# Node phase: table stores and the destination load redistributed over the sync, gpsimd and scalar DMA queues

A Trainium2 kernel in raw Bass, reviewed for correctness before it was run.

## The reference

~~~python
import numpy as np
import jax
import jax.numpy as jnp
def _softmax(x, axis=-1):
    return jax.nn.softmax(x, axis=axis)
def _gelu(x):
    return jax.nn.gelu(x, approximate=True)
def _silu(x):
    return jax.nn.silu(x)
def _sigmoid(x):
    return jax.nn.sigmoid(x)
def _layernorm(x, axis=-1, eps=1e-05):
    m = jnp.mean(x, axis=axis, keepdims=True)
    v = jnp.var(x, axis=axis, keepdims=True)
    return (x - m) / jnp.sqrt(v + eps)
def _scatter_add(tgt, idx, src, axis=0):
    return tgt.at[idx].add(src)
def _segment_sum(src, seg, n):
    return jax.ops.segment_sum(src, seg, n)
kernel_name = 'mk_gnn_resnorm_d1_gnn_r8_328efe'
def setup_inputs(seed: int=0):
    np.random.seed(seed)
    _w = jnp.asarray
    def _rec_inputs():
        import jax
        import jax.numpy as jnp
        _gk = jax.random.key(seed)
        x = -0.000202 + 1 * jax.random.normal(jax.random.fold_in(_gk, 1), (12500, 128), jnp.float32)
        src = jax.random.randint(jax.random.fold_in(_gk, 2), (400000,), 0, 12500, jnp.int32)
        dst = jax.random.randint(jax.random.fold_in(_gk, 3), (400000,), 0, 12500, jnp.int32)
        _o = jnp.argsort(dst, stable=True)
        src = src[_o]
        dst = dst[_o]
        edge_attr_64 = 0.000189758 + 1.00013 * jax.random.normal(jax.random.fold_in(_gk, 11), (400000, 64), jnp.float32)
        return (x, src, dst, edge_attr_64)
    x, src, dst, edge_attr_64 = _rec_inputs()
    def _L0_gnn_setup():
        import jax, jax.numpy as jnp
        import numpy as np
        N_NODES = 6250
        N_EDGES = 100000
        NODE_DIM = 128
        EDGE_DIM = 64
        HID = 64
        LN_EPS = 1e-05
        def _mlp2(h, W1, b1, W2, b2):
            return jax.nn.silu(h @ W1 + b1) @ W2 + b2
        key = jax.random.key(seed)
        ks = jax.random.split(key, 24)
        s = 0.05
        def rn(k, shape):
            return jax.random.normal(k, shape, dtype=jnp.float32) * s
        inp = {'x': jax.random.normal(ks[0], (N_NODES, NODE_DIM), dtype=jnp.float32), 'edge_index': jax.random.randint(ks[1], (2, N_EDGES), 0, N_NODES, dtype=jnp.int32), 'edge_attr': jax.random.normal(ks[2], (N_EDGES, EDGE_DIM), dtype=jnp.float32), 'node_W1': rn(ks[3], (NODE_DIM, HID)), 'node_b1': jnp.zeros((HID,), jnp.float32), 'node_W2': rn(ks[4], (HID, HID)), 'node_b2': jnp.zeros((HID,), jnp.float32), 'edge_W1': rn(ks[5], (EDGE_DIM, HID)), 'edge_b1': jnp.zeros((HID,), jnp.float32), 'edge_W2': rn(ks[6], (HID, HID)), 'edge_b2': jnp.zeros((HID,), jnp.float32), 'msg_W1': rn(ks[7], (3 * HID, HID)), 'msg_b1': jnp.zeros((HID,), jnp.float32), 'msg_W2': rn(ks[8], (HID, HID)), 'msg_b2': jnp.zeros((HID,), jnp.float32), 'upd_W1': rn(ks[9], (NODE_DIM + HID, HID)), 'upd_b1': jnp.zeros((HID,), jnp.float32), 'upd_W2': rn(ks[10], (HID, NODE_DIM)), 'upd_b2': jnp.zeros((NODE_DIM,), jnp.float32), 'ln_g': jnp.ones((NODE_DIM,), jnp.float32), 'ln_b': jnp.zeros((NODE_DIM,), jnp.float32)}
        return inp
    _L0_gnn_all = _L0_gnn_setup()
    _L0_gnn_in = {k: v for k, v in _L0_gnn_all.items() if k in ('node_W1', 'node_b1', 'node_W2', 'node_b2', 'edge_W1', 'edge_b1', 'edge_W2', 'edge_b2', 'msg_W1', 'msg_b1', 'msg_W2', 'msg_b2', 'upd_W1', 'upd_b1', 'upd_W2', 'upd_b2', 'ln_g', 'ln_b')}
    del _L0_gnn_all
    return {'x': x, 'src': src, 'dst': dst, 'edge_attr_64': edge_attr_64, 'L0_gnn_node_W1': _L0_gnn_in['node_W1'], 'L0_gnn_node_b1': _L0_gnn_in['node_b1'], 'L0_gnn_node_W2': _L0_gnn_in['node_W2'], 'L0_gnn_node_b2': _L0_gnn_in['node_b2'], 'L0_gnn_edge_W1': _L0_gnn_in['edge_W1'], 'L0_gnn_edge_b1': _L0_gnn_in['edge_b1'], 'L0_gnn_edge_W2': _L0_gnn_in['edge_W2'], 'L0_gnn_edge_b2': _L0_gnn_in['edge_b2'], 'L0_gnn_msg_W1': _L0_gnn_in['msg_W1'], 'L0_gnn_msg_b1': _L0_gnn_in['msg_b1'], 'L0_gnn_msg_W2': _L0_gnn_in['msg_W2'], 'L0_gnn_msg_b2': _L0_gnn_in['msg_b2'], 'L0_gnn_upd_W1': _L0_gnn_in['upd_W1'], 'L0_gnn_upd_b1': _L0_gnn_in['upd_b1'], 'L0_gnn_upd_W2': _L0_gnn_in['upd_W2'], 'L0_gnn_upd_b2': _L0_gnn_in['upd_b2'], 'L0_gnn_ln_g': _L0_gnn_in['ln_g'], 'L0_gnn_ln_b': _L0_gnn_in['ln_b']}
def reference(x, src, dst, edge_attr_64, L0_gnn_node_W1, L0_gnn_node_b1, L0_gnn_node_W2, L0_gnn_node_b2, L0_gnn_edge_W1, L0_gnn_edge_b1, L0_gnn_edge_W2, L0_gnn_edge_b2, L0_gnn_msg_W1, L0_gnn_msg_b1, L0_gnn_msg_W2, L0_gnn_msg_b2, L0_gnn_upd_W1, L0_gnn_upd_b1, L0_gnn_upd_W2, L0_gnn_upd_b2, L0_gnn_ln_g, L0_gnn_ln_b):
    import jax
    import jax.numpy as jnp
    def _L0_gnn_ref(x, edge_index, edge_attr, node_W1, node_b1, node_W2, node_b2, edge_W1, edge_b1, edge_W2, edge_b2, msg_W1, msg_b1, msg_W2, msg_b2, upd_W1, upd_b1, upd_W2, upd_b2, ln_g, ln_b):
        import jax, jax.numpy as jnp
        import numpy as np
        N_NODES = 6250
        N_EDGES = 100000
        NODE_DIM = 128
        EDGE_DIM = 64
        HID = 64
        LN_EPS = 1e-05
        def _mlp2(h, W1, b1, W2, b2):
            return jax.nn.silu(h @ W1 + b1) @ W2 + b2
        num_nodes = x.shape[0]
        src = edge_index[0]
        dst = edge_index[1]
        h_nodes = _mlp2(x, node_W1, node_b1, node_W2, node_b2)
        h_edges = _mlp2(edge_attr, edge_W1, edge_b1, edge_W2, edge_b2)
        msg_in = jnp.concatenate([h_nodes[dst], h_nodes[src], h_edges], axis=-1)
        msgs = _mlp2(msg_in, msg_W1, msg_b1, msg_W2, msg_b2)
        agg_sum = jax.ops.segment_sum(msgs, dst, num_segments=num_nodes)
        counts = jax.ops.segment_sum(jnp.ones((msgs.shape[0],), msgs.dtype), dst, num_segments=num_nodes)
        agg = agg_sum / jnp.maximum(counts, 1.0)[:, None]
        upd = _mlp2(jnp.concatenate([x, agg], axis=-1), upd_W1, upd_b1, upd_W2, upd_b2)
        out = x + upd
        mu = jnp.mean(out, axis=-1, keepdims=True)
        var = jnp.mean(jnp.square(out - mu), axis=-1, keepdims=True)
        out = (out - mu) * jax.lax.rsqrt(var + LN_EPS) * ln_g + ln_b
        return out
    edge_index = jnp.stack([src, dst])
    x = _layernorm(x + _L0_gnn_ref(x, edge_index, edge_attr_64, L0_gnn_node_W1, L0_gnn_node_b1, L0_gnn_node_W2, L0_gnn_node_b2, L0_gnn_edge_W1, L0_gnn_edge_b1, L0_gnn_edge_W2, L0_gnn_edge_b2, L0_gnn_msg_W1, L0_gnn_msg_b1, L0_gnn_msg_W2, L0_gnn_msg_b2, L0_gnn_upd_W1, L0_gnn_upd_b1, L0_gnn_upd_W2, L0_gnn_upd_b2, L0_gnn_ln_g, L0_gnn_ln_b), axis=-1)
    return x
_drawn_inputs = setup_inputs
def setup_inputs(seed=0):
    import zlib
    import numpy as np
    out = dict(_drawn_inputs(seed))
    spreads = {'L0_gnn_node_b1': (0.0, 2.0),
     'L0_gnn_node_b2': (0.0, 2.0),
     'L0_gnn_edge_b1': (0.0, 2.0),
     'L0_gnn_edge_b2': (0.0, 2.0),
     'L0_gnn_msg_b1': (0.0, 2.0),
     'L0_gnn_msg_b2': (0.0, 2.0),
     'L0_gnn_upd_b1': (0.0, 2.0),
     'L0_gnn_upd_b2': (0.0, 2.0),
     'L0_gnn_ln_g': (1.0, 0.2),
     'L0_gnn_ln_b': (0.0, 0.1)}
    factors = {'edge_attr_64': 8.0,
     'L0_gnn_node_W1': 8.0,
     'L0_gnn_node_W2': 8.0,
     'L0_gnn_edge_W1': 8.0,
     'L0_gnn_edge_W2': 8.0,
     'L0_gnn_msg_W1': 8.0,
     'L0_gnn_msg_W2': 8.0}
    for name, (base, spread) in spreads.items():
        noise = np.random.default_rng([zlib.crc32(name.encode()), seed]).standard_normal(out[name].shape)
        drawn = base * np.exp(spread * noise) if base else spread * noise
        out[name] = jnp.asarray(drawn.astype(out[name].dtype))
    for name, factor in factors.items():
        out[name] = (out[name] * factor).astype(out[name].dtype)
    return out
~~~

## The kernel before

This version passed the check below.

Parts that the change does not touch are left out, as marked.

~~~python
import numpy as np
import concourse.bass as bass
import concourse.mybir as mybir
from contextlib import ExitStack
F32, I32 = mybir.dt.float32, mybir.dt.int32
ALU, ACT, AX = mybir.AluOpType, mybir.ActivationFunctionType, mybir.AxisListType
ds = bass.ds
P = 128
H = 64
D = 128
W = 64
TILES = 5
UE = TILES * P
HALF = UE // 2
ROUND = 25
CHUNKS = [5, 4, 4, 4, 4, 4]
SLOT_AT = [0, 5]
RING = 5
HOTS = 3
BRING = 9
BLAG = BRING - 1
LEAD = 5
GN = 500
GJ = 4
GP = GN // GJ
NB = 512
EPS = 1e-5
SPECIAL = [2, 5, 8, 11, 14, 17, 20, 23]
COLS = dict(vector=53, scalar=75)
COLBUF = 4
LEADIN = 4
HALF_AT = 13
LIST_AT = (21, 8)
LOAD = 32
AT = dict(load=0, ready=0, count=1, mean=2, up=3, hidden=4, down=5, sum=6, norm1=7, affine=8, sum2=9, norm2=10,
          store=15, stored=17)
BANK = 512
# ... lines 38 to 40 left out
def program(nc, a, out, stack):
    def sb(name, shape, dt):
        return stack.enter_context(nc.sbuf_tensor(name, shape, dt))
    def ps(name, shape, dt=F32):
        return stack.enter_context(nc.psum_tensor(name, shape, dt))
    def sem(name):
        return stack.enter_context(nc.semaphore(name))
    N = a["x"].shape[0]
    E = a["edgeT"].shape[1]
    UNITS = E // UE
    GROUPS = N // GN
    ROUNDS = UNITS // ROUND
    WINDOWS = -(-N // W)
    NPAD = N + W
    assert UNITS * UE == E and ROUNDS * ROUND == UNITS and GROUPS * GN == N and ROUNDS == GROUPS
    assert sum(CHUNKS) == ROUND and LEAD + max(AT.values()) < ROUND
    PAIRS = -(-N // (2 * NB))
    whole = N // (2 * NB)
    left = N - whole * 2 * NB
    assert PAIRS == whole + 1 and 0 < left <= NB and left % GJ == 0
    pair_of = [(k * 2 * NB, 2, NB) for k in range(whole)] + [(whole * 2 * NB, 1, left)]
    a_table = nc.dram_tensor("a_table", (NPAD, H), F32, kind="Internal").ap()
    b_table = nc.dram_tensor("b_table", (N, H), F32, kind="Internal").ap()
    agg = sb("agg", [P, NPAD], F32)
    dst = sb("dst", [P, E // P], I32)
    shared = sb("shared", [P, N], F32)
    nT, upper = shared[0:H, :], shared[H:P, :]
# ... lines 68 to 106 left out
    XR = 4
    SR = 3
    xT = [work[:, k * 2 * NB:(k + 1) * 2 * NB] for k in range(XR)]
    n1 = [comb[:, 0, 0:NB], comb[:, 1, 0:NB], b_ring[:, 0:2, :, :].rearrange("p s t n -> p (s t n)")[:, 0:NB]]
    to_ab = sb("to_ab", [P, SR, 2, 2 * GJ, H], F32)
    pad = sb("pad", [W, H], F32)
    rows = e_ring[0:1, :, :].rearrange("p s c -> p (s c)")
# ... lines 114 to 123 left out
    def piece_of_work(k, rows, shape=None):
        t = work[0:rows, k * BANK:(k + 1) * BANK]
        return t.rearrange("p (j n) -> p j n", n=D) if shape else t[:, 0:GN]
    u_xT = piece_of_work(0, D)
    u_x = piece_of_work(1, GP, True)
    mean = piece_of_work(3, H + 1)
    u_hid = piece_of_work(4, H + 1)
    y = piece_of_work(5, GP, True)
    o = piece_of_work(7, GP, True)
    stats = sb("stats", [GP, GJ, 6], F32)
    mv = sb("mv", [GP, GJ, 2], F32)
    rstd = sb("rstd", [GP, GJ], F32)
    var = sb("var", [GP, GJ], F32)
    half = sb("half", [GP, GJ], F32)
    bits = sb("bits", [GP, GJ], I32)
    p_hid = ps("p_hid", [P, 2, BANK])
    p_pre = ps("p_pre", [P, 2, BANK])
    p_sum = ps("p_sum", [P, 2, BANK])
    p_last = ps("p_last", [P, BANK])
    p_up, p_inv, p_down = p_last[0:H, 0:GN], p_last[0:H, 0:GN], p_last[0:GP, :]
    z = p_down.rearrange("p (j n) -> p j n", n=D)
    p_const = ps("p_const", [P, BANK])
    p_iota, p_row = p_const[:, 0:W], p_const[H:P, W:W + 1]
    p_ab = [p_pre[:, :, :], p_sum[:, :, :]]
    p_w, p_a, p_u, p_flag = p_last[:, 0:2 * H], p_last[:, 2 * H:3 * H], p_last[0:H + 1, 3 * H:5 * H], p_last[0:1, 400:401]
    spans = [(k, min(BANK, UNITS - k), bank) for k, bank in zip(range(0, UNITS, BANK), (p_const, p_last))]
    assert spans[-1][0] + spans[-1][1] == UNITS
    CUT = BANK // 4
    pieces = [(k + at, min(CUT, c - at), at, bank) for k, c, bank in spans for at in range(0, c, CUT)]
    ends = sb("ends", [P, 2, len(pieces)], F32)
    s_wx = sem("x_layer_in")
    s_bx = sem("x_bias_in")
    s_wf = sem("first_fold_in")
    s_w = sem("weights_in")
    s_bias = sem("biases_in")
    s_dst = sem("dst_in")
    s_src = sem("src_in")
    s_x = [sem(f"x_in{i}") for i in range(XR)]
    s_const = sem("constants")
    s_pool = sem("pool_constants")
    s_fold = sem("folded")
    s_fcopy = sem("folded_copied")
    s_h = sem("hidden_psum")
    s_n1 = sem("hidden_done")
    s_ab = sem("ab_psum")
    s_abc = sem("ab_copied")
    s_sta = [sem(f"a_stored{i}") for i in range(SR)]
    s_stb = [sem(f"b_stored{i}") for i in range(SR)]
    s_pad = sem("pad_stored")
    s_sf = sem("start_float")
    s_ends = sem("piece_ends")
    s_local = sem("local_dst")
    s_sp = sem("start_spread")
    s_v = sem("vector_chain")
    s_bad = sem("bad_sum")
    s_flag = sem("flag_done")
    e_in = [sem(f"e_in{i}") for i in range(2)]
    d_in = [sem(f"dst_row_in{i}") for i in range(2)]
    a_in = [sem(f"a_in{i}") for i in range(RING)]
    b_in = [sem(f"b_in{i}") for i in range(BRING)]
    list_in = [sem(f"column_list_in{i}") for i in range(2)]
    lead_in = sem("first_columns_in")
    s_nt = sem("nodes_kept")
    col_ok = dict(vector=sem("columns_by_vector"), scalar=sem("columns_by_scalar"))
    second_mm = sem("second_mm")
    hid_mm = sem("hid_mm")
    hid_ok = sem("hid_ok")
    hot_ok = sem("hot_ok")
    pre_mm = sem("pre_mm")
    msg_ok = sem("msg_ok")
    sum_mm = sem("sum_mm")
    sum_ok = sem("sum_ok")
    marks = {str(e.engine): sem(f"mark{n}") for n, e in enumerate((nc.sync, nc.gpsimd, nc.tensor, nc.scalar, nc.vector))}
    gen = {n: sem("gen_" + n) for n in ("in", "b", "hid_mm", "hid", "pre_mm", "pre", "msg", "hot", "sum", "done", "v")}
    bias_loads = [(vecs[:, 0:1], a["node_b2"].unsqueeze(1)), (vecs[:, 1:2], a["edge_b2"].unsqueeze(1)),
                  (b_m1[:, :], a["msg_b1"].unsqueeze(0))]
    first_fold = [(n2T[:, :], a["node_W2T"]), (wm1[:, :, :], a["msg_W1"].rearrange("(w k) n -> k w n", k=H))]
    fold_loads = [(e2T[:, :], a["edge_W2T"]), (m2T[:, :], a["msg_W2T"]), (u1g[:, :], a["upd_W1"][D:D + H, :]),
                  (vecs[:, 2:3], a["msg_b2"].unsqueeze(1))]
    def by(who, units):
        return COLS[who] * len(SPECIAL) * units // ROUND
    assert sum(COLS.values()) == P and len(SPECIAL) % COLBUF == 0
    assert all(by(who, k + 1) - by(who, k) <= LOAD for who in COLS for k in range(ROUND))
    EARLY = BLAG
    FIRST = EARLY * TILES
    later_loads = [
        (w_e1[0:H, 0:H], a["edge_W1"]), (w_e1[H:P, H:P], a["edge_W1"]),
        (b_e1[0:H, :], a["edge_b1"].unsqueeze(1)), (b_e1[H:P, :], a["edge_b1"].unsqueeze(1)),
        (w_ux[:, :], a["upd_W1"][0:D, :]), (b_u1[:, :], a["upd_b1"].unsqueeze(1)),
        (w_u2[0:H, :], a["upd_W2"]), (w_u2[H:H + 1, :], a["upd_b2"].unsqueeze(0)),
        (ln_g[:, :], a["ln_g"].partition_broadcast(P)), (ln_b[:, :], a["ln_b"].partition_broadcast(P)),
    ]
    s_w2 = sem("later_weights_in")
    s_ux = sem("up_x_in")
    s_uc = sem("up_sums_ready")
    s_un = sem("up_counts_psum")
    s_um = sem("up_mean")
    s_uu = sem("up_hidden_psum")
    s_uh = sem("up_hidden")
    s_ud = sem("up_psum")
    s_uv = sem("up_vector_chain")
    s_uo = sem("up_result")
    s_out = sem("out_stored")
    def stores(k, which):
        return len([n for n in range(k) if n % SR == which])
    def table_rows(table, k):
        first, gs, n = pair_of[k]
        return table[first:first + gs * n, :].rearrange("(g p j) n -> p g (j n)", g=gs, j=GJ)
    def staged(k, which):
        _, gs, n = pair_of[k]
        return to_ab[0:n // GJ, k % SR, which, 0:gs * GJ, :].rearrange("p (g j) n -> p g (j n)", j=GJ)
    def sync_nodes(eng):
        LAG = 3
        eng.dma_start(w_n1[:, :], a["node_W1"]).then_inc(s_wx, 16)
        for k in range(PAIRS + LAG):
            if k < PAIRS:
                first, gs, n = pair_of[k]
                if k >= XR:
                    eng.wait_ge(s_h, k - XR + 1)
                eng.dma_start(xT[k % XR][:, 0:gs * n], a["xT"][:, first:first + gs * n]).then_inc(s_x[k % XR], 16)
            if k == 0:
                for rows in (slice(0, H), slice(H, P)):
                    eng.dma_start(b_n1[rows, :], a["node_b1"].unsqueeze(1)).then_inc(s_bx, 16)
            if k == 1:
                for to, of in bias_loads:
                    eng.dma_start(to, of).then_inc(s_bias, 16)
            if k == 4:
                eng.dma_start(src[:, 0:FIRST], a["src"][:, 0:FIRST]).then_inc(s_src, 16)
            if k >= LAG:
                g = k - LAG
                eng.wait_ge(s_abc, g + 1)
                eng.dma_start(table_rows(b_table, g), staged(g, 1)).then_inc(s_stb[g % SR], 16)
        eng.dma_start(src[:, FIRST:], a["src"][:, FIRST:]).then_inc(s_src, 16)
    def a_table_stored(eng):
        for i in range(SR):
            eng.wait_ge(s_sta[i], 16 * stores(PAIRS, i))
        eng.wait_ge(s_pad, 16)
    def pool_nodes(eng):
        eng.iota(iota[:, :], [[1, W]], base=0, channel_multiplier=0,
                 allow_small_or_imprecise_dtypes=True).then_inc(s_pool, 1)
        eng.iota(iota_p[:, :], [[0, 1]], base=-H, channel_multiplier=1,
                 allow_small_or_imprecise_dtypes=True).then_inc(s_pool, 1)
        eng.memset(pad[:, :], 0.0).then_inc(s_pool, 1)
        eng.iota(must[:, ROUND + LEAD:], [[GN, ROUNDS - 1], [0, ROUND]], base=GN, channel_multiplier=0,
                 allow_small_or_imprecise_dtypes=True).then_inc(s_pool, 1)
        eng.memset(agg[0:H + 1, :], 0.0).then_inc(s_pool, 1)
        eng.wait_ge(s_pool, 3)
        eng.dma_start(a_table[N:NPAD, :], pad[:, :]).then_inc(s_pad, 16)
        for k in range(PAIRS):
            eng.wait_ge(s_abc, k + 1)
            eng.dma_start(table_rows(a_table, k), staged(k, 0)).then_inc(s_sta[k % SR], 16)
        for i in range(SR):
            eng.wait_ge(s_stb[i], 16 * stores(PAIRS, i))
    def scalar_nodes(eng):
        for to, of in first_fold:
            eng.dma_start(to, of).then_inc(s_wf, 16)
        eng.wait_ge(s_bx, 32)
        for k in range(PAIRS):
            if k < PAIRS:
                _, gs, n = pair_of[k]
                eng.wait_ge(s_h, k + 1)
                if k >= SR:
                    eng.wait_ge(s_ab, k - SR + 1)
                eng.activation(n1[k % SR][0:gs * H, 0:n].rearrange("k (j p) -> k j p", j=GJ),
                               p_hid[0:gs * H, k % 2, 0:n].rearrange("k (p j) -> k j p", j=GJ),
                               ACT.Silu, bias=b_n1[0:gs * H, :]).then_inc(s_n1, 1)
                first, _, _ = pair_of[k]
                for g in range(gs):
                    last = eng.activation(nT[:, first + g * n:first + (g + 1) * n], p_hid[g * H:(g + 1) * H, k % 2, 0:n],
                                          ACT.Silu, bias=b_n1[g * H:(g + 1) * H, :])
                last.then_inc(s_nt, 1)
            if k < len(fold_loads):
                to, of = fold_loads[k]
                eng.dma_start(to, of).then_inc(s_w, 16)
            if k == 5:
                eng.dma_start(dst[:, :], a["dst"]).then_inc(s_dst, 16)
        for to, of in later_loads:
            eng.dma_start(to, of).then_inc(s_w2, 16)
    def tensor_nodes(eng):
        mm = eng.matmul
        def node_hidden(k):
            _, gs, n = pair_of[k]
            eng.wait_ge(s_x[k % XR], 16 * (k // XR + 1))
            if k >= 2:
                eng.wait_ge(s_nt, k - 1)
            for g in range(gs):
                last = mm(p_hid[g * H:(g + 1) * H, k % 2, 0:n], w_n1[:, :], xT[k % XR][:, g * n:(g + 1) * n],
                          start=True, stop=True)
            last.then_inc(s_h, 1)
        def node_tables(k):
            _, gs, n = pair_of[k]
            eng.wait_ge(s_n1, k + 1)
            if k >= 2:
                eng.wait_ge(s_abc, k - 1)
            rows = n // GJ
            for j in range(GJ):
                for g in range(gs):
                    last = mm(p_ab[k % 2][0:rows, g, j * 2 * H:(j + 1) * 2 * H],
                              n1[k % SR][g * H:(g + 1) * H, j * rows:(j + 1) * rows], w_ab[g * H:(g + 1) * H, :],
                              start=True, stop=True)
            last.then_inc(s_ab, 1)
        eng.wait_ge(s_wx, 16)
        node_hidden(0)
        eng.wait_ge(s_wf, 16 * len(first_fold))
        mm(p_w[0:H, :], n2T[:, :], wm1[:, 0:2, :], start=True, stop=True)
        mm(p_w[H:P, :], n2T[:, :], wm1[:, 0:2, :], start=True, stop=True)
        eng.wait_ge(s_bias, 16 * len(bias_loads))
        eng.wait_ge(s_const, 1)
        for k, part in enumerate((0, 0, 1)):
            mm(p_a, vecs[:, part:part + 1].to_broadcast([H, P]), wm1[:, k, :], start=k == 0, stop=False)
        mm(p_a, ones[0:1, :], b_m1[:, :], start=False, stop=True).then_inc(s_fold, 1)
        node_hidden(1)
        eng.wait_ge(s_fcopy, 2)
        for k in range(PAIRS):
            if 0 < k < PAIRS - 1:
                node_hidden(k + 1)
            node_tables(k)
            if k == 5:
                eng.wait_ge(s_w, 16 * len(fold_loads))
                mm(p_u[0:H, 0:H], m2T[:, :], u1g[:, :], start=True, stop=True)
                mm(p_u[H:H + 1, 0:H], vecs[:, 2:3], u1g[:, :], start=True, stop=True)
                mm(p_u[0:H, H:2 * H], e2T[:, :], wm1[:, 2, :], start=True, stop=True).then_inc(s_fold, 1)
            if k == STARTS_AT:
                eng.wait_ge(s_sf, 1)
                eng.wait_ge(s_fcopy, 4)
                for at, c, bank in spans:
                    last = mm(bank[:, 0:c], ones[0:1, :], startf[:, at:at + c], start=True, stop=True)
                last.then_inc(s_sp, 1)
        eng.wait_ge(s_v, 8)
        mm(p_flag, bad[:, 2:3], ones[:, 0:1], start=True, stop=True).then_inc(s_bad, 1)
        eng.wait_ge(s_abc, PAIRS)
    STARTS_AT = 9
    def local(a0, a1):
        return dst[:, a0:a1].bitcast(F32)
    def vector_nodes(eng):
        eng.memset(ones[:, :], 1.0).then_inc(s_const, 1)
        eng.memset(must[:, 0:ROUND + LEAD], 0.0)
        eng.memset(b_ab[:, 1, :], 0.0)
        eng.memset(of_count[0:H, :], 0.0)
        eng.memset(of_count[H:H + 1, :], 1.0)
        eng.memset(w_e1[0:H, H:P], 0.0)
        eng.memset(w_e1[H:P, 0:H], 0.0).then_inc(s_const, 1)
        eng.memset(msg[:, :, :, H:H + 1], 1.0).then_inc(s_const, 1)
        eng.wait_ge(s_fold, 1)
        eng.tensor_copy(w_ab[:, :], p_w).then_inc(s_fcopy, 1)
        eng.tensor_copy(b_ab[:, 0, :], p_a).then_inc(s_fcopy, 1)
        def late_fold():
            eng.wait_ge(s_fold, 2)
            eng.tensor_copy(w_ug[:, :], p_u[:, 0:H]).then_inc(s_fcopy, 1)
            eng.tensor_copy(wa_ring[0:H, :, :], p_u[0:H, H:2 * H].unsqueeze(1).to_broadcast([H, RING, H])).then_inc(s_fcopy, 1)
        def window_starts():
            eng.wait_ge(s_dst, 16)
            first = dst[0:1, :].rearrange("p (u t) -> p u t", t=TILES)[:, :, 0]
            eng.tensor_copy(win_start[:, :], first).then_inc(s_v, 1)
            eng.tensor_copy(startf[:, :], first).then_inc(s_sf, 1)
        def window_spread():
            eng.wait_ge(s_sp, 1)
            for at, c, bank in spans:
                last = eng.tensor_copy(win_from[:, at:at + c], bank[H:P, 0:c])
        def constants():
            eng.wait_ge(s_pool, 2)
            eng.wait_ge(s_local, len(pieces))
            eng.tensor_scalar(ident[:, 0:W], iota[:, :], float(-H), iota_p[:, :], ALU.add, ALU.is_equal)
            eng.tensor_scalar(ident[:, W:P], iota[:, :], iota_p[:, :], None, ALU.is_equal)
            eng.tensor_copy(p_iota, iota[:, :])
            eng.tensor_copy(p_row, iota_p[H:P, :]).then_inc(s_const, 1)
        def local_dst(piece):
            at0, c, at, bank = pieces[piece]
            def step():
                def view(t):
                    return t.rearrange("p (u t) -> p u t", t=TILES)
                eng.wait_ge(s_v, 1)
                eng.wait_ge(s_sf, 1)
                eng.tensor_tensor(view(local(at0 * TILES, (at0 + c) * TILES)), view(dst[:, at0 * TILES:(at0 + c) * TILES]),
                                  bank[:, at:at + c].unsqueeze(2).to_broadcast([P, c, TILES]),
                                  ALU.subtract).then_inc(s_local, 1)
            return step
        def schedule():
            eng.wait_ge(s_pool, 4)
            eng.wait_ge(s_v, 3)
            eng.tensor_tensor(ahead[:, :], startf[:, :], must[:, 0:UNITS], ALU.subtract).then_inc(s_v, 1)
            eng.wait_ge(s_v, 4)
            eng.tensor_reduce(behind[:, 0:1], ahead[:, :], AX.X, ALU.min).then_inc(s_v, 1)
            eng.wait_ge(s_v, 5)
            eng.tensor_scalar(behind[:, 1:2], behind[:, 0:1], 0.0, None, ALU.is_lt).then_inc(s_v, 1)
        def marks_of_bad():
            eng.wait_ge(s_v, 6)
            eng.tensor_scalar(bad[:, 0:1], spread[:, 0:1], float(W), None, ALU.is_ge)
            eng.tensor_scalar(bad[:, 1:2], spread[:, 1:2], 0.0, None, ALU.is_lt).then_inc(s_v, 1)
            eng.wait_ge(s_v, 7)
            eng.tensor_tensor(bad[:, 2:3], bad[:, 0:1], bad[:, 1:2], ALU.add).then_inc(s_v, 1)
        def piece_end(which, op, piece):
            at0, c, _, _ = pieces[piece]
            def step():
                eng.wait_ge(s_local, piece + 1)
                eng.tensor_reduce(ends[:, which, piece:piece + 1], local(at0 * TILES, (at0 + c) * TILES), AX.X, op)\
                   .then_inc(s_ends, 1)
            return step
        def both_ends():
            eng.wait_ge(s_ends, 2 * len(pieces))
            eng.tensor_reduce(spread[:, 0:1], ends[:, 0, :], AX.X, ALU.max).then_inc(s_v, 1)
            eng.tensor_reduce(spread[:, 1:2], ends[:, 1, :], AX.X, ALU.min).then_inc(s_v, 1)
        steps = [local_dst(n) for n in range(len(pieces))]
        steps += [piece_end(0, ALU.max, n) for n in range(len(pieces))]
        steps += [piece_end(1, ALU.min, n) for n in range(len(pieces))]
        beside = {5: [late_fold], STARTS_AT - 1: [window_starts], STARTS_AT: [window_spread], STARTS_AT + 1: steps[0:2]}
        for k in range(PAIRS):
            _, gs, n = pair_of[k]
            s = k % SR
            eng.wait_ge(s_ab, k + 1)
            if k == 0:
                eng.wait_ge(s_fcopy, 2)
            if k >= SR:
                eng.wait_ge(s_sta[s], 16 * stores(k, s))
                eng.wait_ge(s_stb[s], 16 * stores(k, s))
            rows, parts = n // GJ, gs * GJ
            eng.tensor_tensor(to_ab[0:rows, s, :, 0:parts, :].rearrange("p t q n -> p q t n"),
                              p_ab[k % 2][0:rows, 0:gs, :].rearrange("p g (j t n) -> p (g j) t n", j=GJ, t=2),
                              b_ab[0:rows, :, :].unsqueeze(1).to_broadcast([rows, parts, 2, H]), ALU.add).then_inc(s_abc, 1)
            for step in beside.get(k, []):
                step()
        for step in steps[2:] + [both_ends, schedule, marks_of_bad, constants]:
            step()
        eng.memset(u_hid[H:H + 1, :], 1.0)
        eng.wait_ge(s_bad, 1)
        eng.tensor_copy(flags[:, 0:1], p_flag)
        eng.tensor_tensor(flags[:, 1:2], p_flag, behind[:, 1:2], ALU.add).then_inc(s_flag, 1)
    def wait_alone(eng, s, value):
        eng.wait_ge(s, value)
        eng.sem_inc(marks[str(eng.engine)], 1)
    def window_start(eng, u):
        _, (start,) = nc.values_load_multi_w_load_instructions(
            win_start[0:1, ds(u, 1)], engines=[eng.engine], min_val=0, max_val=N - 1,
            skip_runtime_bounds_check_because="an edge's destination is a node")
        return start
    def chunk_of(i):
        c = next(c for c in range(len(CHUNKS)) if i < sum(CHUNKS[:c + 1]))
        return c, i - sum(CHUNKS[:c])
    def spot(i):
        c, at = chunk_of(i)
        return SLOT_AT[c % 2] + at
    def chunk_value(r, c, each):
        return each * ((len(CHUNKS) // 2) * r + c // 2 + 1)
    def b_slot(i):
        return i % BLAG if i < ROUND - 1 else BLAG
    def gathered(i):
        return [k for k in range(TILES) if not (i in SPECIAL and k == TILES - 1)]
    def b_value(r, i):
        each = [16 * len(gathered(j)) for j in range(ROUND) if b_slot(j) == b_slot(i)]
        so_far = [16 * len(gathered(j)) for j in range(i + 1) if b_slot(j) == b_slot(i)]
        return sum(each) * r + sum(so_far)
    def cols_value(who, r, i):
        k = SPECIAL.index(i)
        chunks = next(c for c in range(i + LEADIN) if by(who, c) >= COLS[who] * (k + 1))
        return r * ROUND + chunks
    def copied_columns(eng, who, copy, chunk):
        first, last = by(who, chunk), by(who, chunk + 1)
        _, nodes = nc.values_load_multi_w_load_instructions(
            lists[who][:, chunk, 0:last - first], engines=[eng.engine], min_val=0, max_val=N - 1,
            skip_runtime_bounds_check_because="an edge's source is a node")
        of = [nT[:, ds(node, 1)] for node in nodes]
        for j in range(last - first):
            if j % 3 == 0:
                for ap in of[j:j + 3]:
                    eng.lower_ap(ap)
            special, at = divmod(first + j, COLS[who])
            at += COLS["vector"] if who == "scalar" else 0
            end = copy(colbuf[:, special % COLBUF, at:at + 1], of[j])
        return end
    def a_value(r, i):
        return 16 * ((ROUND // RING) * r + i // RING + 1)
    def choose(eng, first, body, general, steps, last=None):
        eng.wait_ge(s_flag, 1)
        outside = eng.value_load(flags[0:1, 0:1], min_val=0, max_val=2 * P)
        off_schedule = eng.value_load(flags[0:1, 1:2], min_val=0, max_val=2 * P + 1)
        with eng.If(off_schedule == 0):
            first(eng)
            body(eng, 0, None, {})
            with eng.Fori(0, GROUPS - 1) as g:
                body(eng, g + 1, g, {LEAD + at: step for at, step in steps.items()})
            if last:
                last(eng)
            for at in sorted(steps):
                steps[at](eng, GROUPS - 1, None)
        with eng.Else():
            with eng.If(outside == 0):
                first(eng)
                with eng.Fori(0, ROUNDS) as r:
                    body(eng, r, None, {})
                if last:
                    last(eng)
            with eng.Else():
                general(eng)
            with eng.Fori(0, GROUPS) as g:
                for at in sorted(steps):
                    steps[at](eng, g, None)
    def second_layer(eng, k, i):
        return eng.matmul(p_pre[:, i % 2, k * H:(k + 1) * H], comb[:, i % 2, k * P:(k + 1) * P],
                          wa_ring[:, i % RING, :], start=k == 0, stop=False)
    def source_term(eng, i, slot):
        n = len(gathered(i))
        last = eng.matmul(p_pre[:, i % 2, 0:n * H], ident[:, :],
                          b_ring[:, slot, 0:n, :].rearrange("p k n -> p (k n)"), start=False, stop=n == TILES)
        if i in SPECIAL:
            last = eng.matmul(p_pre[:, i % 2, n * H:(n + 1) * H], colbuf[:, SPECIAL.index(i) % COLBUF, :],
                              w_ab[0:H, H:2 * H], start=False, stop=True)
        return last
    def window_sums(eng, i):
        for k in range(TILES):
            last = eng.matmul(p_sum[0:H + 1, i % 2, 0:W], msg[:, i % 2, k, :],
                              hot_ring[:, i % HOTS, k, :], start=k == 0, stop=k == TILES - 1)
        return last
    def scalar_message(eng, i, of):
        return eng.activation(msg[:, i % 2, :, 0:H], of, ACT.Silu)
    def scalar_hidden(eng, i, bank):
        for part in range(2):
            rows = slice(part * H, (part + 1) * H)
            last = eng.activation(comb[0:H, i % 2, part * HALF:(part + 1) * HALF], p_hid[rows, bank, 0:HALF],
                                  ACT.Silu, bias=b_e1[rows, :])
        return last
    def load_list(eng, chunk, at, n, done):
        for who in COLS:
            eng.dma_start(lists[who][:, at:at + n, :].rearrange("o k n -> o (k n)"),
                          a["cols_" + who][ds(chunk * LOAD, n * LOAD)].unsqueeze(0)).then_inc(done, 16)
    def sync_first(eng):
        load_list(eng, 0, 0, LEADIN, lead_in)
        load_list(eng, LEADIN, LEADIN, HALF_AT, list_in[0])
        a_table_stored(eng)
    def sync_last(eng):
        eng.wait_ge(list_in[0], 32 * ROUNDS + 32)
    def vector_first(eng):
        eng.wait_ge(lead_in, 32)
        eng.wait_ge(s_nt, PAIRS)
        for chunk in range(LEADIN):
            copied_columns(eng, "vector", eng.tensor_copy, chunk).then_inc(col_ok["vector"], 1)
    def vector_last(eng):
        wait_alone(eng, sum_ok, ROUNDS * ROUND + 1)
    def scalar_first(eng):
        eng.wait_ge(lead_in, 32)
        eng.wait_ge(s_nt, PAIRS)
        for chunk in range(LEADIN):
            copied_columns(eng, "scalar", eng.copy, chunk).then_inc(col_ok["scalar"], 1)
    def sync_round(eng, r, g, steps):
        for i in range(ROUND):
            c, at = chunk_of(i)
            if at == 0:
                n = CHUNKS[c]
                first = r * (ROUND * UE) + i * UE
                here = slice(spot(i), spot(i) + n)
                wait_alone(eng, second_mm, r * ROUND + i + LEAD - CHUNKS[c - 1])
                cols = a["edgeT"][:, ds(first, n * UE)].rearrange("k (u c) -> k u c", c=UE)
                for part in range(2):
                    eng.dma_start(e_ring[part * H:(part + 1) * H, here, :], cols[:, :, part * HALF:(part + 1) * HALF])\
                       .then_inc(e_in[c % 2], 16)
                eng.dma_start(dst_ring[:, here, :].rearrange("p u c -> p (u c)"),
                              a["dst_row"][ds(first, n * UE)].partition_broadcast(H)).then_inc(d_in[c % 2], 16)
            start = window_start(eng, r * ROUND + i)
            wait_alone(eng, second_mm, r * ROUND + i + 1)
            eng.dma_start(wa_ring[H:P, i % RING, :], a_table[ds(start, W), :]).then_inc(a_in[i % RING], 16)
            if i in LIST_AT:
                half = LIST_AT.index(i)
# ... lines 585 to 588 left out
                load_list(eng, chunk + LEADIN, LEADIN + half * HALF_AT, n, list_in[half])
            if i in steps:
                steps[i](eng, g, None)
    def pool_gathers(eng, units):
        for u in units:
# ... lines 594 to 596 left out
            for k in gathered(i):
                eng.indirect_dma_start(b_ring[:, b_slot(i), k, :], None, b_table,
                                       bass.IndirectOffsetOnAxis(ap=src[:, u * TILES + k:u * TILES + k + 1], axis=0))\
                   .then_inc(b_in[b_slot(i)], 16)
    def hidden_mm(eng, r, i):
# ... lines 602 to 604 left out
        eng.matmul(p_hid[:, i % 2, 0:HALF], w_e1[:, :], e_ring[:, spot(i), :], start=True, stop=True)\
           .then_inc(hid_mm, 1)
    def tensor_round(eng, r, g, steps):
        hidden_mm(eng, r, 0)
        hidden_mm(eng, r, 1)
        for i in range(ROUND):
# ... lines 611 to 626 left out
            source_term(eng, i, b_slot(i)).then_inc(pre_mm, 1)
            if i in steps:
                steps[i](eng, g, None)
        wait_alone(eng, sum_ok, r * ROUND + ROUND - 1)
        eng.wait_ge(msg_ok, r * ROUND + ROUND)
        window_sums(eng, ROUND - 1).then_inc(sum_mm, 1)
    def scalar_round(eng, r, g, steps):
        def front(i):
            eng.wait_ge(hid_mm, r * ROUND + i + 1)
            scalar_hidden(eng, i, i % 2).then_inc(hid_ok, 1)
        front(0)
        for i in range(ROUND):
# ... lines 639 to 644 left out
            scalar_message(eng, i, p_pre[:, i % 2, 0:TILES * H].rearrange("p (k n) -> p k n", n=H)).then_inc(msg_ok, 1)
            if i in steps:
                steps[i](eng, g, None)
    def vector_round(eng, r, g, steps):
        def front(i):
            c, at = chunk_of(i)
            u = r * ROUND + i
            eng.tensor_tensor(hot_ring[:, i % HOTS, :, :],
                              dst[:, ds(u * TILES, TILES)].bitcast(F32).unsqueeze(2).to_broadcast([P, TILES, W]),
                              p_iota.unsqueeze(1).to_broadcast([P, TILES, W]), ALU.is_equal)
            if at == 0:
# ... lines 656 to 666 left out
        for i in range(ROUND):
# ... lines 668 to 674 left out
            if i >= 1:
                add_sums(i - 1)
            if i in steps:
                steps[i](eng, g, r * ROUND + i + 1)
        add_sums(ROUND - 1)
    def nothing(eng):
        pass
    def up_load(eng, g, u):
        eng.dma_start(u_xT[:, :], a["xT"][:, ds(g * GN, GN)]).then_inc(s_ux, 16)
        eng.dma_start(u_x[:, :, :], a["x"][ds(g * GN, GN), :].rearrange("(p j) n -> p j n", j=GJ)).then_inc(s_ux, 16)
    def up_store(eng, g, u):
# ... lines 686 to 709 left out
    NEWTON = 3
    ROOT_GUESS = 0x5F3759DF
    MOMENTS = 5 + 3 * NEWTON
    LINKS = 7 + 2 * MOMENTS
# ... lines 714 to 763 left out
    def sync_general(eng):
        with eng.Fori(0, UNITS) as u:
# ... lines 766 to 769 left out
            eng.dma_start(src_raw[:, :], a["src"][:, ds(u * TILES, TILES)]).then_inc(gen["in"], 16)
            eng.dma_start(dst_raw[:, :], a["dst"][:, ds(u * TILES, TILES)]).then_inc(gen["in"], 16)
    def pool_general(eng):
        a_table_stored(eng)
        for u in range(EARLY):
            eng.wait_ge(b_in[b_slot(u)], 16 * len(gathered(u)))
        with eng.Fori(0, UNITS) as u:
            wait_alone(eng, gen["in"], 64 * u + 64)
            for k in range(TILES):
                eng.indirect_dma_start(b_ring[:, 0, k, :], None, b_table,
                                       bass.IndirectOffsetOnAxis(ap=src_raw[:, k:k + 1], axis=0))\
                   .then_inc(gen["b"], 16)
                eng.indirect_dma_start(a_rows[:, k, :], None, a_table,
                                       bass.IndirectOffsetOnAxis(ap=dst_raw[:, k:k + 1], axis=0))\
                   .then_inc(gen["b"], 16)
# ... lines 785 to 828 left out
    with nc.Block() as block:
# ... lines 830 to 847 left out
        def _(eng):
            tensor_nodes(eng)
            eng.wait_ge(s_nt, PAIRS)
            eng.sem_inc(second_mm, LEAD)
            eng.wait_ge(s_w2, 16 * len(later_loads))
# ... lines 853 to 866 left out
def _laid_out(inputs):
# ... lines 868 to 870 left out
    d = {k: g[k] for k in keep}
    d["xT"] = g["x"].T
    d["edgeT"] = g["edge_attr_64"].T
    for k in ("node_W2", "edge_W2", "msg_W2"):
        d[k + "T"] = g[k].T
    for k in ("src", "dst"):
        d[k] = g[k].reshape(-1, P).T
    d["dst_row"] = g["dst"].reshape(-1)
    special = g["src"].reshape(-1, ROUND, TILES, P)[:, SPECIAL, TILES - 1, :]
    chunks = special.shape[0] * ROUND
    for who, (first, last) in dict(vector=(0, COLS["vector"]), scalar=(COLS["vector"], P)).items():
        part = special[:, :, first:last].reshape(-1)
        at = [COLS[who] * len(SPECIAL) * k // ROUND for k in range(chunks + 1)]
        listed = np.zeros((chunks + LEADIN + ROUND, LOAD), part.dtype)
# ... lines 885 to 888 left out
def kernel(**inputs):
# ... lines 890 to 893 left out
    aps = {k[3:]: nc.dram_tensor(k, t.shape, mybir.dt.from_np(t.dtype), kind="ExternalInput").ap()
           for k, t in arrays.items()}
    out = nc.dram_tensor("out", inputs["x"].shape, F32, kind="ExternalOutput").ap()
# ... lines 897 to 900 left out
~~~

## The change

The node phase is meant to run without the sync queue waiting on the table sums. The sync engine now only loads, gpsimd stores `b_table` (the table it later gathers from), and scalar stores `a_table` two pairs behind its activations. The destination indices are loaded on sync in two parts. Partition 0 comes early because the window starts need only that row, and the other 127 rows follow after the x tiles. The in-place subtraction that makes destinations local moves after the pair loop, where the whole array is present.

~~~diff
--- before.py
+++ after.py
@@ -232,28 +232,24 @@
     def staged(k, which):
         _, gs, n = pair_of[k]
         return to_ab[0:n // GJ, k % SR, which, 0:gs * GJ, :].rearrange("p (g j) n -> p g (j n)", j=GJ)
     def sync_nodes(eng):
-        LAG = 3
         eng.dma_start(w_n1[:, :], a["node_W1"]).then_inc(s_wx, 16)
-        for k in range(PAIRS + LAG):
-            if k < PAIRS:
-                first, gs, n = pair_of[k]
-                if k >= XR:
-                    eng.wait_ge(s_h, k - XR + 1)
-                eng.dma_start(xT[k % XR][:, 0:gs * n], a["xT"][:, first:first + gs * n]).then_inc(s_x[k % XR], 16)
+        for k in range(PAIRS):
+            first, gs, n = pair_of[k]
+            if k >= XR:
+                eng.wait_ge(s_h, k - XR + 1)
+            eng.dma_start(xT[k % XR][:, 0:gs * n], a["xT"][:, first:first + gs * n]).then_inc(s_x[k % XR], 16)
             if k == 0:
                 for rows in (slice(0, H), slice(H, P)):
                     eng.dma_start(b_n1[rows, :], a["node_b1"].unsqueeze(1)).then_inc(s_bx, 16)
             if k == 1:
                 for to, of in bias_loads:
                     eng.dma_start(to, of).then_inc(s_bias, 16)
             if k == 4:
                 eng.dma_start(src[:, 0:FIRST], a["src"][:, 0:FIRST]).then_inc(s_src, 16)
-            if k >= LAG:
-                g = k - LAG
-                eng.wait_ge(s_abc, g + 1)
-                eng.dma_start(table_rows(b_table, g), staged(g, 1)).then_inc(s_stb[g % SR], 16)
+                eng.dma_start(dst[0:1, :], a["dst"][0:1, :]).then_inc(s_dst, 16)
+        eng.dma_start(dst[1:P, :], a["dst"][1:P, :]).then_inc(s_dst, 16)
         eng.dma_start(src[:, FIRST:], a["src"][:, FIRST:]).then_inc(s_src, 16)
     def a_table_stored(eng):
         for i in range(SR):
             eng.wait_ge(s_sta[i], 16 * stores(PAIRS, i))
@@ -270,12 +266,16 @@
         eng.wait_ge(s_pool, 3)
         eng.dma_start(a_table[N:NPAD, :], pad[:, :]).then_inc(s_pad, 16)
         for k in range(PAIRS):
             eng.wait_ge(s_abc, k + 1)
-            eng.dma_start(table_rows(a_table, k), staged(k, 0)).then_inc(s_sta[k % SR], 16)
+            eng.dma_start(table_rows(b_table, k), staged(k, 1)).then_inc(s_stb[k % SR], 16)
         for i in range(SR):
             eng.wait_ge(s_stb[i], 16 * stores(PAIRS, i))
     def scalar_nodes(eng):
+        LAG = 2
+        def store_a(k):
+            eng.wait_ge(s_abc, k + 1)
+            eng.dma_start(table_rows(a_table, k), staged(k, 0)).then_inc(s_sta[k % SR], 16)
         for to, of in first_fold:
             eng.dma_start(to, of).then_inc(s_wf, 16)
         eng.wait_ge(s_bx, 32)
         for k in range(PAIRS):
@@ -294,10 +294,12 @@
                 last.then_inc(s_nt, 1)
             if k < len(fold_loads):
                 to, of = fold_loads[k]
                 eng.dma_start(to, of).then_inc(s_w, 16)
-            if k == 5:
-                eng.dma_start(dst[:, :], a["dst"]).then_inc(s_dst, 16)
+            if k >= LAG:
+                store_a(k - LAG)
+        for k in range(PAIRS - LAG, PAIRS):
+            store_a(k)
         for to, of in later_loads:
             eng.dma_start(to, of).then_inc(s_w2, 16)
     def tensor_nodes(eng):
         mm = eng.matmul
@@ -391,8 +393,9 @@
             at0, c, at, bank = pieces[piece]
             def step():
                 def view(t):
                     return t.rearrange("p (u t) -> p u t", t=TILES)
+                eng.wait_ge(s_dst, 32)
                 eng.wait_ge(s_v, 1)
                 eng.wait_ge(s_sf, 1)
                 eng.tensor_tensor(view(local(at0 * TILES, (at0 + c) * TILES)), view(dst[:, at0 * TILES:(at0 + c) * TILES]),
                                   bank[:, at:at + c].unsqueeze(2).to_broadcast([P, c, TILES]),
@@ -425,9 +428,9 @@
             eng.tensor_reduce(spread[:, 1:2], ends[:, 1, :], AX.X, ALU.min).then_inc(s_v, 1)
         steps = [local_dst(n) for n in range(len(pieces))]
         steps += [piece_end(0, ALU.max, n) for n in range(len(pieces))]
         steps += [piece_end(1, ALU.min, n) for n in range(len(pieces))]
-        beside = {5: [late_fold], STARTS_AT - 1: [window_starts], STARTS_AT: [window_spread], STARTS_AT + 1: steps[0:2]}
+        beside = {5: [late_fold], STARTS_AT - 1: [window_starts], STARTS_AT: [window_spread]}
         for k in range(PAIRS):
             _, gs, n = pair_of[k]
             s = k % SR
             eng.wait_ge(s_ab, k + 1)
@@ -441,9 +444,9 @@
                               p_ab[k % 2][0:rows, 0:gs, :].rearrange("p g (j t n) -> p (g j) t n", j=GJ, t=2),
                               b_ab[0:rows, :, :].unsqueeze(1).to_broadcast([rows, parts, 2, H]), ALU.add).then_inc(s_abc, 1)
             for step in beside.get(k, []):
                 step()
-        for step in steps[2:] + [both_ends, schedule, marks_of_bad, constants]:
+        for step in steps + [both_ends, schedule, marks_of_bad, constants]:
             step()
         eng.memset(u_hid[H:H + 1, :], 1.0)
         eng.wait_ge(s_bad, 1)
         eng.tensor_copy(flags[:, 0:1], p_flag)
~~~

## The check

The check is the build for the chip, then a run in the instruction-level simulator with its race detector on. The run must end, and the outputs must be finite and agree with the reference within bounds. The ways it can end:

A. it passes
B. a data race: two accesses to the same memory (SBUF, PSUM or DRAM) that nothing orders, a PSUM bank conflict among them
C. a semaphore race: a wait that different increments can meet, or an increment or clear that is not ordered with a wait and can change what the wait sees
D. deadlock or hang: instructions wait on each other for ever, whether the build finds the cycle, the simulator stops, or the run times out
E. NaN or inf turns up in an output or on the way
F. wrong values: finite, but they differ from the reference by more than the check allows
G. a read of memory that was never written or still holds another tile's data, or an access out of bounds
H. the build refuses the kernel: no space, an operand or instruction that the hardware rules do not allow, or a check of the builder such as low-precision accumulation
I. the chip stops the program with an error

## The review, before the run

Sizes: N = 12500 gives PAIRS = 13 (12 full, 212 left), UNITS = 625, 5 pieces, SR = 3, XR = 4.

**s_dst, the place that deserves the least trust.** `dst[0:1, :]` (sync, k = 4) and `dst[1:P, :]` (sync, after the loop) each add 16. `window_starts` waits for 16 and `local_dst` for 32. The 32 is the full total and is safe.

The 16 is a partial count. The second load is issued once sync has seen `s_h` >= 9. For that, tensor needs only `s_abc` >= 5, from `node_tables(6)`. Vector's wait comes after its pair 8, so nothing puts that wait before the second load. On silicon this is weak. The Trainium skill's page "DMA: Bandwidth & Descriptors" says an HWDGE copy on k engines posts 16 − k at once, and that two loads in flight should not share a semaphore. A 127-row load runs on one engine and posts 15 immediately.

Two things soften it for this check:
- Sync reaches the second load only after pairs 5 to 8 have been loaded and multiplied. The first load is 12.5 KB and has long landed by then.
- The version that passed already has this shape. `src[:, 0:FIRST]` and `src[:, FIRST:]` both go to `s_src` on the same queue, and the split at `FIRST = EARLY * TILES` makes sense only with a wait at 16. That wait is not shown, so this is an inference.

**Staging ring to_ab.** Vector writes slot k % 3 after `s_sta[s]` and `s_stb[s]` reach `16 * stores(k, s)`. The a-store (scalar) and the b-store (gpsimd) each wait for `s_abc` >= k + 1. The next store into a slot needs the next sum, so each of these semaphores has one DMA in flight. Safe.

**b_table.** gpsimd stores all 13 pairs, then waits for every `s_stb[i]` total before `pool_nodes` ends, so early gathers read finished rows. `n1[2]` lies in `b_ring`. Its last use is pair 11, finished before `s_abc` reaches 13. Safe.

**a_table.** `a_table_stored` waits for all `s_sta` totals and for `s_pad`. It is called in `sync_first` and `pool_general`, so readers are covered whichever engine issued the stores. Safe.

**Deadlock on scalar.** At iteration k, `store_a(k-2)` waits for `s_abc` >= k − 1.
- That needs `node_tables(k-2)`, whose `s_n1` scalar posted at iteration k − 2.
- `node_hidden(k-1)` precedes it on tensor and needs `s_nt` >= k − 2, posted at iteration k − 3.
- Vector's sum k − 2 needs a-store k − 5, issued at iteration k − 3.
- The four fold loads go out at iterations 0 to 3, before tensor's wait at k = 5. `late_fold` runs after vector has posted `s_abc` = 6.
- The last two stores follow the loop.

No cycle.

**Deadlock on sync and vector.** Sync waits only on `s_h`. `dst[0:1]` leaves at k = 4. `window_starts` at pair 8 feeds `s_sf`, which tensor needs at k = 9. `window_spread` then waits for `s_sp`, which tensor posts after `node_tables(9)`. No cycle.

**dst in place.** `window_starts` reads partition 0 while the second load writes partitions 1 to 127, which are disjoint. `local_dst` waits for `s_dst` 32, `s_v` 1 and `s_sf` 1 before overwriting dst. All five pieces run after `window_spread` has waited for `s_sp`. `s_local` still reaches 5 and the `s_v` chain still counts 1, 3, 4 to 8.

**PSUM.** The spread starts stay in `p_const` and `p_last`. `constants` overwrites `p_const` only after `s_local` = 5, and the `p_flag` matmul waits for `s_v` 8. Moving two pieces later changes no bank sharing.

**Earlier src[:, FIRST:] load.** It no longer waits for `s_abc`. `src` has no visible second use, and its declaration is not shown.

**Shapes and numerics.** The two dst slices cover all 128 rows once. No arithmetic changed, so wrong values or NaN would need a race first.

The real doubt is whether the detector objects to the wait at 16. The `s_src` precedent weighs against that, but the code remains fragile for hardware.

Chances: A 0.57, B 0.04, C 0.33, D 0.02, E 0.005, F 0.01, G 0.01, H 0.01, I 0.005.

Forecast: A

## The result

The version failed with a semaphore race.

~~~text
SemaphoreRace: DVE (I-28644) waits for semaphore $105 dst_in >= 16, which can be met by SP (I-65) (incremented it to 16) and also by SP (I-82) (incremented it to 32): on hardware the wait may pass after either.
~~~

## The repair

A later version passed the same check. Against the failing version:

~~~diff
--- before.py
+++ after.py
@@ -150,18 +150,19 @@
     assert spans[-1][0] + spans[-1][1] == UNITS
     CUT = BANK // 4
     pieces = [(k + at, min(CUT, c - at), at, bank) for k, c, bank in spans for at in range(0, c, CUT)]
     ends = sb("ends", [P, 2, len(pieces)], F32)
     s_wx = sem("x_layer_in")
     s_bx = sem("x_bias_in")
     s_wf = sem("first_fold_in")
     s_w = sem("weights_in")
     s_bias = sem("biases_in")
+    s_d0 = sem("dst_of_row_0_in")
     s_dst = sem("dst_in")
     s_src = sem("src_in")
     s_x = [sem(f"x_in{i}") for i in range(XR)]
     s_const = sem("constants")
     s_pool = sem("pool_constants")
     s_fold = sem("folded")
     s_fcopy = sem("folded_copied")
     s_h = sem("hidden_psum")
     s_n1 = sem("hidden_done")
@@ -241,19 +242,19 @@
             eng.dma_start(xT[k % XR][:, 0:gs * n], a["xT"][:, first:first + gs * n]).then_inc(s_x[k % XR], 16)
             if k == 0:
                 for rows in (slice(0, H), slice(H, P)):
                     eng.dma_start(b_n1[rows, :], a["node_b1"].unsqueeze(1)).then_inc(s_bx, 16)
             if k == 1:
                 for to, of in bias_loads:
                     eng.dma_start(to, of).then_inc(s_bias, 16)
             if k == 4:
                 eng.dma_start(src[:, 0:FIRST], a["src"][:, 0:FIRST]).then_inc(s_src, 16)
-                eng.dma_start(dst[0:1, :], a["dst"][0:1, :]).then_inc(s_dst, 16)
+                eng.dma_start(dst[0:1, :], a["dst"][0:1, :]).then_inc(s_d0, 16)
         eng.dma_start(dst[1:P, :], a["dst"][1:P, :]).then_inc(s_dst, 16)
         eng.dma_start(src[:, FIRST:], a["src"][:, FIRST:]).then_inc(s_src, 16)
     def a_table_stored(eng):
         for i in range(SR):
             eng.wait_ge(s_sta[i], 16 * stores(PAIRS, i))
         eng.wait_ge(s_pad, 16)
     def pool_nodes(eng):
         eng.iota(iota[:, :], [[1, W]], base=0, channel_multiplier=0,
                  allow_small_or_imprecise_dtypes=True).then_inc(s_pool, 1)
@@ -368,19 +369,19 @@
         eng.memset(msg[:, :, :, H:H + 1], 1.0).then_inc(s_const, 1)
         eng.wait_ge(s_fold, 1)
         eng.tensor_copy(w_ab[:, :], p_w).then_inc(s_fcopy, 1)
         eng.tensor_copy(b_ab[:, 0, :], p_a).then_inc(s_fcopy, 1)
         def late_fold():
             eng.wait_ge(s_fold, 2)
             eng.tensor_copy(w_ug[:, :], p_u[:, 0:H]).then_inc(s_fcopy, 1)
             eng.tensor_copy(wa_ring[0:H, :, :], p_u[0:H, H:2 * H].unsqueeze(1).to_broadcast([H, RING, H])).then_inc(s_fcopy, 1)
         def window_starts():
-            eng.wait_ge(s_dst, 16)
+            eng.wait_ge(s_d0, 16)
             first = dst[0:1, :].rearrange("p (u t) -> p u t", t=TILES)[:, :, 0]
             eng.tensor_copy(win_start[:, :], first).then_inc(s_v, 1)
             eng.tensor_copy(startf[:, :], first).then_inc(s_sf, 1)
         def window_spread():
             eng.wait_ge(s_sp, 1)
             for at, c, bank in spans:
                 last = eng.tensor_copy(win_from[:, at:at + c], bank[H:P, 0:c])
         def constants():
             eng.wait_ge(s_pool, 2)
@@ -388,19 +389,19 @@
             eng.tensor_scalar(ident[:, 0:W], iota[:, :], float(-H), iota_p[:, :], ALU.add, ALU.is_equal)
             eng.tensor_scalar(ident[:, W:P], iota[:, :], iota_p[:, :], None, ALU.is_equal)
             eng.tensor_copy(p_iota, iota[:, :])
             eng.tensor_copy(p_row, iota_p[H:P, :]).then_inc(s_const, 1)
         def local_dst(piece):
             at0, c, at, bank = pieces[piece]
             def step():
                 def view(t):
                     return t.rearrange("p (u t) -> p u t", t=TILES)
-                eng.wait_ge(s_dst, 32)
+                eng.wait_ge(s_dst, 16)
                 eng.wait_ge(s_v, 1)
                 eng.wait_ge(s_sf, 1)
                 eng.tensor_tensor(view(local(at0 * TILES, (at0 + c) * TILES)), view(dst[:, at0 * TILES:(at0 + c) * TILES]),
                                   bank[:, at:at + c].unsqueeze(2).to_broadcast([P, c, TILES]),
                                   ALU.subtract).then_inc(s_local, 1)
             return step
         def schedule():
             eng.wait_ge(s_pool, 4)
             eng.wait_ge(s_v, 3)
~~~

## Which parts matter

Each of these was run through the same check:

- only the part of the repair at lines 159 to 159 (from `s_dst = sem("dst_in")`) of the failing version: failed with a semaphore race, as before
- only the part of the repair at lines 397 to 397 (from `eng.wait_ge(s_dst, 32)`) of the failing version: failed with a semaphore race, as before
- the repair without its part at lines 250 to 250 (from `eng.dma_start(dst[0:1, :], a["dst"][0:1, :]).then_inc(s_dst, 16)`) of the failing version: deadlocked ("DeadlockException: Deadlock detected! / simulate(): machine quiescent with 7 timeline(s) still parked — deadlock: /   core 0 I-11807: parked on SemWait { wait: SyncWait { sync_type: semaphore, id: 127, ant_name: Some("start_float"), wait_mode: sem_ge_imm, wait_value: Some(1), wait_reg: None }, receive_overhead_ns: 12 }")
- the repair without its part at lines 377 to 377 (from `eng.wait_ge(s_dst, 16)`) of the failing version: failed with a semaphore race ("SemaphoreRace: The program ends on core 0 but no engine of the core is ordered after these semaphore increments. Wait for each on core 0 before the program ends (a plain Pool drain also waits for Pool's own DMAs): /   semaphore $105 dst_of_row_0_in: SP (I-65) (incremented it to 16)")
- the repair without its part at lines 397 to 397 (from `eng.wait_ge(s_dst, 32)`) of the failing version: deadlocked ("DeadlockException: Deadlock detected! / simulate(): machine quiescent with 9 timeline(s) still parked — deadlock: /   core 0 I-11844: parked on DeviceAcquire { device: Engine { engine: PE, component: WAIT_STAGE }, role: OTHER, parts: DeviceParts { mask: 65535, mode: 0 } }")

## Why

**The fault.** The change splits one destination load into two and counts both on one semaphore. In the k == 4 trip sync issues `eng.dma_start(dst[0:1, :], a["dst"][0:1, :]).then_inc(s_dst, 16)`. After the loop it issues `eng.dma_start(dst[1:P, :], a["dst"][1:P, :]).then_inc(s_dst, 16)`. `window_starts` keeps `eng.wait_ge(s_dst, 16)`, which was the full total when there was a single load and is now half of 32.

A wait for a partial count names the first load alone if the second increment cannot happen until the wait has passed. Nothing arranges that here:

- With PAIRS = 13 and XR = 4, sync's last wait in the loop, at k = 12, is `s_h` >= 9.
- That value comes from `node_hidden(8)`, which tensor runs in its k = 7 trip. The vector progress tensor waits for before it is `s_abc` >= 5, in `node_tables(6)`.
- Scalar's part, `s_nt` >= 7, lies behind `store_a(3)`, which needs `s_abc` >= 4.
- Vector reaches `window_starts` only after it has posted `s_abc` = 9.

So sync can issue the second load before vector reaches its wait. The message says this: the wait on `dst_in` >= 16 can be met by I-65, which brings it to 16, and also by I-82, which brings it to 32. These are the first and second loads. The previous version had one load and one increment, so its 16 was a full total.

**The repair.** Row 0 gets its own semaphore `s_d0`, and the other 127 rows keep `s_dst`. Each of the two then has one DMA of 16 and is waited on for its whole total. `window_starts` waits for `s_d0` 16. `local_dst` waits for `s_dst` 16. Row 0 is still ordered for `local_dst`, because that step also waits for `s_v` 1 and `s_sf` 1, which the copies in `window_starts` post after the `s_d0` wait. This cures the race rather than hiding it: the wait now names exactly the load it needs.

**The parts.** The two edits run alone, the declaration at line 159 and the wait at line 397, each failed as before.

- Without line 250, `s_d0` is never raised. Vector stops in `window_starts`, ahead of the copy that posts `s_sf`. Tensor, after `node_tables(9)`, waits for `s_sf`, which is the `start_float` wait in the message.
- Without line 377, no instruction waits for `s_d0`, and the checker reports its increment as unwaited at the end of the program.
- Without line 397, `s_dst` ends at 16 while `local_dst` asks for 32. By the code, tensor then waits after its loop for `s_v` 8, which vector posts only after `local_dst`. The message names the PE wait stage and no semaphore.

So all three edits at the two ends of the semaphores are needed together, and the declaration supplies their name.

The moved stores of `a_table` and `b_table`, the later place of the `local_dst` steps and the earlier `src[:, FIRST:]` load are untouched by the repair, which passed. They needed no repair, but moving the `b_table` stores off sync also removed its `s_abc` waits; by the code, the last of them, for 13, would have put a load after the loop behind vector's wait.

**Not settled.** Waiting for 32 in `window_starts` would also remove the partial wait, at the cost of the early start; not run. `src[:, 0:FIRST]` and `src[:, FIRST:]` still share `s_src` in the version that passed. The lines that wait on it are not printed, so why that pair is accepted is not shown.

## On a chip

A partial count on a shared semaphore could do harm in principle: the Trainium skill's page "DMA: Bandwidth & Descriptors" says the early engine completions of a later DMA can fill the count for an earlier one on the same semaphore, and a 127-row load there runs on one engine and posts 15 at once. A reader that only such a wait orders after the first load could then read row 0 of `dst` before it has landed and take wrong window starts. Here the first load is issued several trips earlier, and vector's wait already lies behind x loads issued after it on the same queue, whose increments by that page land after each engine's earlier writes, so row 0 should have landed; no run on a chip is shown.

## The review in hindsight

The review found the fault and then talked itself out of it. It named the wait, wrote "The 16 is a partial count" and concluded "nothing puts that wait before the second load". That is the tool's message, and it was enough to forecast C.

The wrong step was "Two things soften it for this check". The first, "has long landed by then", is about time, while the race detector goes by order; its own chain ending at `s_abc` >= 5 had already shown that nothing puts the second increment after the wait.

The second took `s_src` as a precedent with "the split at `FIRST = EARLY * TILES` makes sense only with a wait at 16". The review marked this as an inference, but still let an unseen wait outweigh a visible one. Even if some wait at 16 exists there, it could be accepted because its own ordering differs, so it could not clear `s_dst`.

The remaining checks, on the staging ring, the tables, the scalar order and PSUM, agree with the repaired version passing with those parts unchanged.

## What to carry to other kernels

When one DMA is split in two, recheck every wait on its semaphore: a threshold that was the full total becomes a partial count. For a wait below the total, look for an order that lets only the counted increments meet it, such as a chain of waits that puts the next increment after it; the first transfer being much earlier in time is no such order. Otherwise one cure is to give each load its own semaphore and change increment and wait together, since the runs of the repair with one of those edits left out deadlocked or left an increment that nothing waits for.
